# Mask preparation for the first row tile on GpSimd during the prologue

A Trainium2 kernel in raw Bass, reviewed for correctness before it was run.

## The reference

~~~python
import numpy as np
import jax
import jax.numpy as jnp
def _softmax(x, axis=-1):
    return jax.nn.softmax(x, axis=axis)
def _gelu(x):
    return jax.nn.gelu(x, approximate=True)
def _silu(x):
    return jax.nn.silu(x)
def _sigmoid(x):
    return jax.nn.sigmoid(x)
def _layernorm(x, axis=-1, eps=1e-05):
    m = jnp.mean(x, axis=axis, keepdims=True)
    v = jnp.var(x, axis=axis, keepdims=True)
    return (x - m) / jnp.sqrt(v + eps)
def _scatter_add(tgt, idx, src, axis=0):
    return tgt.at[idx].add(src)
def _segment_sum(src, seg, n):
    return jax.ops.segment_sum(src, seg, n)
kernel_name = 'mk_adj_preln_d1_adj_r2_d8f14c'
def setup_inputs(seed: int=0):
    np.random.seed(seed)
    _w = jnp.asarray
    def _rec_inputs():
        import jax
        import jax.numpy as jnp
        _gk = jax.random.key(seed)
        x = -0.0005207 + 1.001 * jax.random.normal(jax.random.fold_in(_gk, 1), (4096, 128), jnp.float32)
        _a = jax.random.bernoulli(jax.random.fold_in(_gk, 2), 0.000488281, (4096, 4096))
        _a = jnp.logical_or(_a, jnp.swapaxes(_a, -1, -2))
        _a = jnp.logical_or(_a, jnp.eye(4096, dtype=bool))
        adj = _a.astype(jnp.int32)
        return (x, adj)
    x, adj = _rec_inputs()
    def _L0_gnn_setup():
        import jax, jax.numpy as jnp
        import numpy as np
        N = 4096
        D_IN = 128
        D_OUT = 128
        NEG_INF = -9000000000000000.0
        key = jax.random.key(seed)
        k1, k2, k3, k4 = jax.random.split(key, 4)
        node_features = jax.random.normal(k1, (N, D_IN), dtype=jnp.float32)
        adjacency_matrix = jax.random.randint(k2, (N, N), 0, 2, dtype=jnp.int32)
        W = jax.random.normal(k3, (D_OUT, D_IN), dtype=jnp.float32) / np.sqrt(D_IN)
        b_W = jnp.zeros((D_OUT,), dtype=jnp.float32)
        a_vec = jax.random.normal(k4, (2 * D_OUT,), dtype=jnp.float32) / np.sqrt(2 * D_OUT)
        b_a = jnp.zeros((1,), dtype=jnp.float32)
        return {'node_features': node_features, 'adjacency_matrix': adjacency_matrix, 'W': W, 'b_W': b_W, 'a_vec': a_vec, 'b_a': b_a}
    _L0_gnn_all = _L0_gnn_setup()
    _L0_gnn_in = {k: v for k, v in _L0_gnn_all.items() if k in ('W', 'b_W', 'a_vec', 'b_a')}
    del _L0_gnn_all
    return {'x': x, 'adj': adj, 'L0_gnn_W': _L0_gnn_in['W'], 'L0_gnn_b_W': _L0_gnn_in['b_W'], 'L0_gnn_a_vec': _L0_gnn_in['a_vec'], 'L0_gnn_b_a': _L0_gnn_in['b_a']}
def reference(x, adj, L0_gnn_W, L0_gnn_b_W, L0_gnn_a_vec, L0_gnn_b_a):
    import jax
    import jax.numpy as jnp
    def _L0_gnn_ref(node_features, adjacency_matrix, W, b_W, a_vec, b_a):
        import jax, jax.numpy as jnp
        import numpy as np
        N = 4096
        D_IN = 128
        D_OUT = 128
        NEG_INF = -9000000000000000.0
        h = node_features @ W.T + b_W
        a1, a2 = (a_vec[:D_OUT], a_vec[D_OUT:])
        e = (h @ a1)[:, None] + (h @ a2)[None, :] + b_a[0]
        e = jnp.where(e > 0, e, 0.2 * e)
        scores = jnp.where(adjacency_matrix > 0, e, jnp.float32(NEG_INF))
        attention = jax.nn.softmax(scores, axis=1)
        h_prime = attention @ h
        return h_prime
    h = jnp.maximum(_layernorm(x, axis=-1), 0.0)
    x = x + _L0_gnn_ref(h, adj, L0_gnn_W, L0_gnn_b_W, L0_gnn_a_vec, L0_gnn_b_a)
    return x
_drawn_inputs = setup_inputs
def setup_inputs(seed=0):
    import zlib
    import numpy as np
    out = dict(_drawn_inputs(seed))
    spreads = {'L0_gnn_b_W': (0.0, 0.1)}
    factors = {}
    for name, (base, spread) in spreads.items():
        noise = np.random.default_rng([zlib.crc32(name.encode()), seed]).standard_normal(out[name].shape)
        drawn = base * np.exp(spread * noise) if base else spread * noise
        out[name] = jnp.asarray(drawn.astype(out[name].dtype))
    for name, factor in factors.items():
        out[name] = (out[name] * factor).astype(out[name].dtype)
    return out
~~~

## The kernel before

This version passed the check below.

~~~python
import math
from contextlib import ExitStack
import concourse.bass as bass
from concourse import mybir
P = 128
ALU = mybir.AluOpType
ACT = mybir.ActivationFunctionType
F32 = mybir.dt.float32
I32 = mybir.dt.int32
BF16 = mybir.dt.bfloat16
F16 = mybir.dt.float16
AX_X = mybir.AxisListType.X
AX_XY = mybir.AxisListType.XY
RMAX = bass.bass_isa.ReduceOp.max
LN_EPS = 1e-5
SLOPE = 0.2
NEG_INF = -9e15
LOW_SCALE = 2048.0
SHIFT = 11 * math.log(2.0)
SHIFT_MAX = 2.75
SPREAD_MAX = 12.0
def gat_layer_kernel(nc, x, adj, W, b_W, a_vec, b_a, out):
    N, DIN = x.shape
    DOUT = W.shape[0]
    assert DIN == P and DOUT == P and N % P == 0
    NT = N // P
    NF = DOUT + 1
    BT = 8
    BC = BT * P
    NB = N // BC
    QC = N // 2
    PER = 2
    NIT = NT // PER
    LEAD = 2
    AHEAD = 3
    CT = 4
    NCH = NT // CT
    STEPS = 8
    with ExitStack() as ctx:
        def sb(name, shape, dt):
            return ctx.enter_context(nc.sbuf_tensor(name, shape, dt))
        def sem(name):
            return ctx.enter_context(nc.semaphore(name))
        adj_sb = sb("adj_sb", [P, 2 * PER, QC], I32)
        sgn = sb("sgn", [P, PER, N], BF16)
        code = sb("code", [P, PER, N], BF16)
        t_row = sb("t_row", [P, N], F32)
        ct = sb("ct", [P, 4, BC], F16)
        dt_ = sb("dt_", [P, 4, BC], F16)
        U = sb("U", [P, NT, 2 * NF], F16)
        V = sb("V", [P, NT, 2 * NF], F16)
        H = sb("H", [P, NT, NF], F32)
        x_sb = sb("x_sb", [P, NT, DIN], F32)
        Z = sb("Z", [P, NT, NF], F32)
        hT = sb("hT", [P, CT * P * 2], F32)
        fin = sb("fin", [P, PER, 2, 2 * NF], F32)
        mix = sb("mix", [P, PER, 3, DOUT], F32)
        Wn = sb("Wn", [P, DIN], F32)
        WT = sb("WT", [P, DOUT + 2], F32)
        a_sb = sb("a_sb", [P, 2], F32)
        b_col = sb("b_col", [P, 1], F32)
        b_row = sb("b_row", [P, DOUT], F32)
        ba_row = sb("ba_row", [P, 1], F32)
        ident = sb("ident", [P, P], F32)
        identb = sb("identb", [P, P], BF16)
        ones = sb("ones", [P, P], F32)
        wa2 = sb("wa2", [P, P], F32)
        bbc = sb("bbc", [P, P], F32)
        stats = sb("stats", [P, NT, 6], F32)
        mv = sb("mv", [P, NT, 2], F32)
        rstd = sb("rstd", [P, 2, NT], F32)
        cc = sb("cc", [P, 2], F32)
        scol = sb("scol", [P, NT], F32)
        negs = sb("negs", [P, NT], F32)
        tcol = sb("tcol", [P, NT], F32)
        zz = sb("zz", [P, 4, NT], F32)
        ab = sb("ab", [P, 2, NT], F32)
        ew = sb("ew", [P, 4, NT], F32)
        tmx = sb("tmx", [P, 2, NCH], F32)
        tt = sb("tt", [P, 10], F32)
        gg = sb("gg", [P, 8], F32)
        den = sb("den", [P, NT], F32)
        rg = sb("rg", [P, NT], F32)
        low_unit = sb("low_unit", [P, DOUT], F32)
        rden = sb("rden", [P, NT], F32)
        bad = sb("bad", [P, NT + 4], F32)
        flag = sb("flag", [P, 1], I32)
        c_half = sb("c_half", [P, 1], F32)
        c_one = sb("c_one", [P, 1], F32)
        c_eps = sb("c_eps", [P, 1], F32)
        uf = sb("uf", [P, 2, CT, NF], F32)
        wsq = uf[:, 0, 0, 0:DIN]
        vf = sb("vf", [P, 2, CT, NF], F32)
        vd = sb("vd", [P, 2, CT, NF], F32)
        tx = sb("tx", [P, 3], F32)
        warm = sb("warm", [P, 1], F32)
        ps_t = ctx.enter_context(nc.psum_tensor("ps_t", [P, 4, 512], F32))
        ps_a = ctx.enter_context(nc.psum_tensor("ps_a", [P, 4, 512], F32))
        def tbank(i):
            return ps_t[:, i, :].bitcast(BF16)
        s_adj = [sem(f"s_adj{i}") for i in range(2 * PER)]
        s_x = [sem(f"s_x{i}") for i in range(NCH // 2)]
        s_w = sem("s_w")
        s_cst = sem("s_cst")
        s_bbc = sem("s_bbc")
        s_wsq = sem("s_wsq")
        s_wT = sem("s_wT")
        s_wTs = sem("s_wTs")
        s_wa = sem("s_wa")
        s_was = sem("s_was")
        s_dve = sem("s_dve")
        s_act = sem("s_act")
        s_pl = sem("s_pl")
        s_g = sem("s_g")
        s_var = sem("s_var")
        s_std = sem("s_std")
        s_xn = sem("s_xn")
        s_xT = sem("s_xT")
        s_hT = sem("s_hT")
        s_h = sem("s_h")
        s_hs = sem("s_hs")
        s_tr = sem("s_tr")
        s_z = sem("s_z")
        s_ew = sem("s_ew")
        u_low = sem("u_low")
        v_scaled = sem("v_scaled")
        v_high = sem("v_high")
        v_left = sem("v_left")
        v_low = sem("v_low")
        s_b = sem("s_b")
        s_R = sem("s_R")
        s_s = sem("s_s")
        s_gate = sem("s_gate")
        s_st = sem("s_st")
        s_hd = sem("s_hd")
        s_tp = sem("s_tp")
        s_neg = sem("s_neg")
        s_ab = sem("s_ab")
        s_idb = sem("s_idb")
        s_xb = sem("s_xb")
        sgn_ready = sem("sgn_ready")
        code_ready = sem("code_ready")
        tp_ready = sem("tp_ready")
        d_ready = sem("d_ready")
        c_ready = sem("c_ready")
        mm_done = sem("mm_done")
        fin_a = sem("fin_a")
        fin_b = sem("fin_b")
        s_den = sem("s_den")
        s_rden = sem("s_rden")
        s_rg = sem("s_rg")
        p_low = sem("p_low")
        p_sum = sem("p_sum")
        p_att = sem("p_att")
        res_ready = sem("res_ready")
        s_out = sem("s_out")
        s_bad = sem("s_bad")
        s_flag = sem("s_flag")
        g_adj = sem("g_adj")
        g_dve = sem("g_dve")
        g_sc = sem("g_sc")
        g_exp = sem("g_exp")
        g_tp = sem("g_tp")
        g_ev = sem("g_ev")
        g_mm = sem("g_mm")
        g_res = sem("g_res")
        g_out = sem("g_out")
        adj_t = adj.rearrange("(g p) n -> p g n", p=P)
        x_t = x.rearrange("(g p) d -> p g d", p=P)
        out_t = out.rearrange("(g p) d -> p g d", p=P)
        def chained(eng, s):
            count = [0]
            def step(ins):
                count[0] += 1
                ins.then_inc(s, 1)
                eng.wait_ge(s, count[0])
            return step
        with nc.Block() as block:
            def rounds(eng, body, first=1):
                for it in range(first):
                    body(it)
                with eng.Fori(first, NIT - 1) as it:
                    body(it)
                body(NIT - 1)
            def past(eng, s, it, per, value):
                if isinstance(it, int):
                    if per * it + value > 0:
                        eng.wait_ge(s, per * it + value)
                else:
                    eng.wait_ge(s, it * per + value)
            def last_round(it):
                return isinstance(it, int) and it == NIT - 1
            def hooked(step, before):
                def body(it):
                    for n in range(PER * NB):
                        if isinstance(it, int) and it == 0 and n in before:
                            before[n]()
                        step(it, n)
                return body
            def finish_step(k, stage):
                return NB * (k + 1) + LEAD + stage
            def finishes(it, n, stages, finish):
                for k in range(PER):
                    for stage in stages:
                        back, at = divmod(finish_step(k, stage), PER * NB)
                        if at == n and not (isinstance(it, int) and it < back):
                            finish(it - back, k, stage)
            def finishes_after(stages, finish):
                for k in range(PER):
                    for stage in stages:
                        if finish_step(k, stage) >= PER * NB:
                            finish(NIT - 1, k, stage)
            @block.sync
            def _(sp):
                def load_x(c):
                    r = slice(2 * c * CT, 2 * (c + 1) * CT)
                    sp.dma_start(x_sb[:, r, :], x_t[:, r, :]).then_inc(s_x[c], 16)
                load_x(0)
                sp.dma_start(Wn[:], W).then_inc(s_w, 16)
                for k in range(2):
                    sp.dma_start(a_sb[:, k:k + 1], a_vec[k * P:(k + 1) * P].rearrange("(p a) -> p a", a=1)
                                 ).then_inc(s_w, 16)
                sp.dma_start(b_col[:], b_W.rearrange("(p a) -> p a", a=1)).then_inc(s_w, 16)
                for c in range(1, NCH // 2):
                    load_x(c)
                sp.dma_start(ba_row[:], b_a.rearrange("(a n) -> a n", a=1).to_broadcast([P, 1])).then_inc(s_b, 16)
                sp.dma_start(b_row[:], b_W.rearrange("(a n) -> a n", a=1).to_broadcast([P, DOUT])).then_inc(s_b, 16)
                for h in range(2 * PER):
                    sp.dma_start(adj_sb[:, h, :],
                                 adj_t[:, h // 2, (h % 2) * QC:(h % 2 + 1) * QC]).then_inc(s_adj[h], 16)
                def load(it):
                    tile = [sp.snap(it * PER + k) if not isinstance(it, int) else it * PER + k for k in range(PER)]
                    for h in range(2 * PER):
                        past(sp, sgn_ready, it, 2 * PER, h + 1 - 2 * PER)
                        sp.dma_start(adj_sb[:, h:h + 1, :],
                                     adj_t[:, bass.ds(tile[h // 2], 1), (h % 2) * QC:(h % 2 + 1) * QC]
                                     ).then_inc(s_adj[h], 16)
                def store(it):
                    first = it * PER if isinstance(it, int) else sp.snap(it * PER)
                    past(sp, res_ready, it, PER, PER)
                    sp.dma_start(out_t[:, bass.ds(first, PER), :],
                                 Z[:, bass.ds(first, PER), 0:DOUT]).then_inc(s_out, 16)
                load(1)
                with sp.Fori(2, NIT) as it:
                    load(it)
                    store(it - 2)
                store(NIT - 2)
                store(NIT - 1)
                sp.wait_ge(s_out, 16 * NIT)
            @block.scalar
            def _(act):
                def signs(it, h):
                    past(act, s_adj[h], it, 16, 16)
                    past(act, code_ready, it, PER * NB, 2 * h + 2 - PER * NB)
                    nc.scalar.activation(sgn[:, h // 2, (h % 2) * QC:(h % 2 + 1) * QC], adj_sb[:, h, :], ACT.Sign,
                                         bias=c_half[:, 0:1]).then_inc(sgn_ready, 1)
                def c_part(it, n):
                    past(act, d_ready, it, PER * NB, n + 1)
                    past(act, mm_done, it, PER * NB, n + 1 - 4)
                    nc.scalar.activation(ct[:, n % 4, :], tbank(n % 4), ACT.Relu,
                                         bias=c_one[:, 0:1]).then_inc(c_ready, 1)
                def finish(it, k, stage):
                    past(act, mm_done, it, PER * NB, NB * (k + 1))
                    past(act, res_ready, it, PER, k + 1 - PER)
                    nc.scalar.activation(fin[:, k, 0, :], ps_a[:, 2 * k, 0:2 * NF], ACT.Copy,
                                         scale=ab[:, 0, bass.ds(it * PER + k, 1)]).then_inc(fin_a, 1)
                def relu_chunk(c):
                    act.wait_ge(s_xT, c + 1)
                    if c >= 2:
                        act.wait_ge(s_h, c - 1)
                    nc.scalar.activation(hT[:, (c % 2) * 512:(c % 2) * 512 + 512], ps_t[:, c % 2, :],
                                         ACT.Relu).then_inc(s_hT, 1)
                def take_chunk(c):
                    act.wait_ge(s_h, c + 1)
                    nc.scalar.activation(t_row[:, c * 512:(c + 1) * 512], ps_t[:, 2 + c % 2, :],
                                         ACT.Identity, bias=cc[:, 1:2]).then_inc(s_tr, 1)
                    act.wait_ge(s_st, c + 1)
                    k = 2 * (c % 2)
                    nc.scalar.activation(
                        H[:, c * CT:(c + 1) * CT, 0:DOUT].rearrange("p (k a) n -> p k a n", k=2),
                        ps_a[:, k:k + 2, 0:2 * (DOUT + 2)].rearrange("p k (a n) -> p k a n", a=2)[:, :, :, 0:DOUT],
                        ACT.Copy).then_inc(s_hs, 1)
                def high(c):
                    act.wait_ge(v_scaled, c + 1)
                    nc.scalar.activation(V[:, c * CT:(c + 1) * CT, 0:NF], vf[:, c % 2], ACT.Copy).then_inc(v_high, 1)
                def low(c):
                    act.wait_ge(v_left, c + 1)
                    nc.scalar.activation(V[:, c * CT:(c + 1) * CT, NF:2 * NF], vd[:, c % 2], ACT.Copy,
                                         scale=LOW_SCALE).then_inc(v_low, 1)
                act.wait_ge(s_cst, 1)
                act.wait_ge(s_wsq, 1)
                nc.scalar.activation(gg[:, 1:2], gg[:, 0:1], ACT.Sqrt).then_inc(s_wsq, 1)
                act.wait_ge(s_var, NCH // 2)
                nc.scalar.activation(rstd[:, 0, :], mv[:, :, 1], ACT.Sqrt, bias=c_eps[:, 0:1]).then_inc(s_std, 1)
                nc.scalar.activation(warm[:], c_half[:], ACT.Exp)
                def weights(q):
                    r = slice(2 * CT * q, 2 * CT * (q + 1))
                    if q == 0:
                        act.wait_ge(s_R, 1)
                    act.wait_ge(s_st, 2 * q + 2)
                    nc.scalar.activation(ew[:, 0, r], tcol[:, r], ACT.Exp, bias=tt[:, 2:3]).then_inc(s_ew, 1)
                    nc.scalar.activation(ew[:, 1, r], tcol[:, r], ACT.Exp, bias=tt[:, 3:4],
                                         scale=SLOPE).then_inc(s_ew, 1)
                def row_factors():
                    act.wait_ge(s_z, 2)
                    nc.scalar.activation(ab[:, 0, :], zz[:, 1, :], ACT.Exp)
                    nc.scalar.activation(ab[:, 1, :], zz[:, 3, :], ACT.Exp).then_inc(s_ab, 1)
                relu_chunk(0)
                act.wait_ge(s_was, 3)
                for c in range(NCH):
                    if c + 1 < NCH:
                        relu_chunk(c + 1)
                    take_chunk(c)
                    if c % 2 == 1:
                        weights(c // 2)
                    elif c >= 2:
                        signs(0, c // 2 - 1)
                    if 2 <= c < NCH - 1:
                        high(c - 2)
                    if 3 <= c < NCH - 1:
                        low(c - 3)
                signs(0, 3)
                def split_v(*pieces):
                    for kind, c in pieces:
                        kind(c)
                before = {
                    0: lambda: split_v((high, 5), (low, 4)),
                    1: lambda: split_v((high, 6), (low, 5)),
                    2: lambda: split_v((high, 7), (low, 6), (low, 7)),
                    3: row_factors,
                }
                def step(it, n):
                    if n % 2 == 0 and not (isinstance(it, int) and it == 0 and n == 0):
                        h = n // 2 + AHEAD
                        if h < 2 * PER:
                            signs(it, h)
                        elif not last_round(it):
                            signs(it + 1, h - 2 * PER)
                    c_part(it, n)
                    finishes(it, n, [0], finish)
                rounds(act, hooked(step, before), first=2)
                finishes_after([0], finish)
            @block.vector
            def _(dve):
                step_ = chained(dve, s_dve)
                def codes(it, n):
                    past(dve, sgn_ready, it, 2 * PER, n // 2 + 1)
                    past(dve, tp_ready, it, PER * NB, n + 1 - PER * NB)
                    r = slice((n % NB) * BC, (n % NB + 1) * BC)
                    nc.vector.scalar_tensor_tensor(code[:, n // NB, r], t_row[:, r],
                                                   negs[:, bass.ds(it * PER + n // NB, 1)],
                                                   sgn[:, n // NB, r], ALU.is_gt, ALU.add).then_inc(code_ready, 1)
                def d_part(it, n):
                    past(dve, tp_ready, it, PER * NB, n + 1)
                    past(dve, mm_done, it, PER * NB, n + 1 - 4)
                    nc.vector.tensor_scalar(dt_[:, n % 4, :], tbank(n % 4), 1.0, None,
                                            ALU.is_equal).then_inc(d_ready, 1)
                def finish(it, k, stage):
                    g = bass.ds(it * PER + k, 1)
                    if stage == 1:
                        past(dve, fin_a, it, PER, k + 1)
                        nc.vector.scalar_tensor_tensor(fin[:, k, 1, :], ps_a[:, 2 * k + 1, 0:2 * NF],
                                                       ab[:, 1, g], fin[:, k, 0, :],
                                                       ALU.mult, ALU.add).then_inc(fin_b, 1)
                    elif stage == 2:
                        past(dve, fin_b, it, PER, k + 1)
                        nc.vector.scalar_tensor_tensor(den[:, g], fin[:, k, 1, 2 * NF - 1:2 * NF], 1.0 / LOW_SCALE,
                                                       fin[:, k, 1, DOUT:NF], ALU.mult, ALU.add).then_inc(s_den, 1)
                    elif stage == 3:
                        past(dve, s_den, it, PER, k + 1)
                        nc.vector.reciprocal(rden[:, g], den[:, g]).then_inc(s_rden, 1)
                    else:
                        past(dve, s_rden, it, PER, k + 1)
                        nc.vector.tensor_scalar(rg[:, g], rden[:, g], gg[:, 3:4], None,
                                                ALU.mult).then_inc(s_rg, 1)
                def statistics(q):
                    dve.wait_ge(s_x[q], 16)
                    for g in range(2 * CT * q, 2 * CT * (q + 1)):
                        last = nc.vector.bn_stats(stats[:, g, :], x_sb[:, g, :])
                    step_(last)
                    for g in range(2 * CT * q, 2 * CT * (q + 1)):
                        last = nc.vector.bn_aggr(mv[:, g, :], stats[:, g, :])
                    last.then_inc(s_var, 1)
                def normalise(c):
                    for g in range(c * CT, (c + 1) * CT):
                        last = nc.vector.tensor_scalar(Z[:, g, 0:DIN], x_sb[:, g, :], mv[:, g, 0:1],
                                                       rstd[:, 1, g:g + 1], ALU.subtract, ALU.mult)
                    last.then_inc(s_xn, 1)
                def s_and_t(c):
                    k = 2 * (c % 2)
                    r = slice(c * CT, (c + 1) * CT)
                    v = ps_a[:, k:k + 2, 0:2 * (DOUT + 2)].rearrange("p k (a n) -> p k a n", a=2)
                    dve.wait_ge(s_h, c + 1)
                    nc.vector.tensor_scalar(scol[:, r].rearrange("p (k a) -> p k a", k=2), v[:, :, :, DOUT],
                                            cc[:, 0:1], None, ALU.add).then_inc(s_s, 1)
                    nc.vector.tensor_scalar(tcol[:, r].rearrange("p (k a) -> p k a", k=2), v[:, :, :, DOUT + 1],
                                            cc[:, 1:2], None, ALU.add).then_inc(s_st, 1)
                    dve.wait_ge(s_s, c + 1)
                    nc.vector.tensor_scalar(negs[:, r], scol[:, r], -1.0, None, ALU.mult).then_inc(s_neg, 1)
                def split_u(c):
                    r = slice(c * CT, (c + 1) * CT)
                    dve.wait_ge(s_ew, 2 * (c // 2) + 2)
                    dve.wait_ge(s_hs, c + 1)
                    step_(nc.vector.tensor_tensor(uf[:, 0], H[:, r, :],
                                                  ew[:, 0, r].to_broadcast([P, CT, NF]), ALU.mult))
                    step_(nc.vector.tensor_copy(U[:, r, 0:NF], uf[:, 0]))
                    if c >= 1:
                        dve.wait_ge(u_low, c)
                    step_(nc.vector.tensor_tensor(uf[:, 1], uf[:, 0], U[:, r, 0:NF], ALU.subtract))
                    nc.vector.tensor_scalar(U[:, r, NF:2 * NF], uf[:, 1], LOW_SCALE, None, ALU.mult).then_inc(u_low, 1)
                statistics(0)
                dve.wait_ge(s_w, 64)
                step_(nc.vector.tensor_tensor(wsq, Wn[:], Wn[:], ALU.mult))
                nc.vector.tensor_reduce(gg[:, 0:1], wsq, AX_X, ALU.add).then_inc(s_wsq, 1)
                dve.wait_ge(s_cst, 1)
                nc.vector.tensor_scalar(bbc[:], ones[:], b_col[:, 0:1], None, ALU.mult).then_inc(s_bbc, 1)
                nc.vector.tensor_scalar(H[:, :, DOUT], ones[:, 0:NT], 1.0, None, ALU.mult).then_inc(s_hd, 1)
                statistics(1)
                dve.wait_ge(s_wsq, 2)
                nc.vector.tensor_scalar(gg[:, 2:3], gg[:, 1:2], 1.01 * float(DIN) ** 0.5, 1e-30,
                                        ALU.mult, ALU.max).then_inc(s_g, 1)
                statistics(2)
                statistics(3)
                dve.wait_ge(s_std, 1)
                step_(nc.vector.reciprocal(rstd[:, 1, :], rstd[:, 0, :]))
                normalise(0)
                dve.wait_ge(s_g, 2)
                step_(nc.vector.reciprocal(gg[:, 6:7], gg[:, 3:4]))
                dve.wait_ge(s_wT, 1)
                nc.vector.tensor_scalar(WT[:, 0:DOUT], ps_a[:, 0, 0:DOUT], gg[:, 6:7], None, ALU.mult).then_inc(s_wTs, 1)
                dve.wait_ge(s_wa, 1)
                nc.vector.tensor_copy(WT[:, DOUT:DOUT + 2], ps_a[:, 1, 0:2]).then_inc(s_was, 1)
                nc.vector.tensor_scalar(wa2[:], ones[:], ps_a[:, 1, 1:2], None, ALU.mult).then_inc(s_was, 1)
                step_(nc.vector.tensor_copy(cc[:], ps_a[:, 2, 0:2]))
                dve.wait_ge(s_b, 32)
                nc.vector.tensor_tensor(cc[:, 0:1], cc[:, 0:1], ba_row[:], ALU.add).then_inc(s_was, 1)
                dve.wait_ge(s_was, 3)
                normalise(1)
                normalise(2)
                def scale_point():
                    dve.wait_ge(s_tp, 2)
                    nc.vector.tensor_scalar(tt[:, 2:3], tx[:, 0:1], -1.0, SHIFT, ALU.mult, ALU.add)
                    nc.vector.tensor_scalar(tt[:, 3:4], tx[:, 0:1], -SLOPE, SHIFT, ALU.mult, ALU.add).then_inc(s_R, 1)
                for c in range(NCH):
                    if c + 3 < NCH:
                        normalise(c + 3)
                    s_and_t(c)
                    if c == 0:
                        dve.wait_ge(s_st, 1)
                        nc.vector.tensor_reduce(tt[:, 0:1], tcol[:, 0:CT], AX_X, ALU.max).then_inc(s_tp, 1)
                    if c == 1:
                        scale_point()
                    if c in (3, 5, 7):
                        split_u(c - 3)
                        split_u(c - 2)
                    if c in (4, 6):
                        dve.wait_ge(s_neg, 1)
                        dve.wait_ge(s_tr, c - 2)
                        codes(0, c // 2 - 2)
                dve.wait_ge(s_st, NCH)
                nc.vector.tensor_reduce(tt[:, 4:5], tcol[:], AX_X, ALU.max)
                nc.vector.tensor_reduce(tt[:, 5:6], tcol[:], AX_X, ALU.min, negate=True).then_inc(s_tp, 1)
                dve.wait_ge(s_neg, NCH)
                dve.wait_ge(s_tr, NCH)
                def row_exponents():
                    dve.wait_ge(s_tp, 4)
                    step_(nc.vector.tensor_tensor(tt[:, 6:7], tx[:, 1:2], tx[:, 0:1], ALU.subtract))
                    nc.vector.tensor_scalar(tt[:, 7:8], tt[:, 6:7], SLOPE, None, ALU.mult)
                    nc.vector.tensor_tensor(tt[:, 8:9], tx[:, 1:2], tx[:, 2:3], ALU.add)
                    nc.vector.tensor_scalar(zz[:, 0, :], scol[:], tx[:, 1:2], 1.0 - SLOPE, ALU.add, ALU.mult)
                    step_(nc.vector.tensor_scalar(zz[:, 2, :], scol[:], tx[:, 1:2], SLOPE - 1.0, ALU.add, ALU.mult))
                    nc.vector.tensor_scalar(zz[:, 1, :], zz[:, 0, :], 0.0, tt[:, 6:7], ALU.min,
                                            ALU.subtract).then_inc(s_z, 1)
                    nc.vector.tensor_scalar(zz[:, 3, :], zz[:, 2, :], 0.0, tt[:, 7:8], ALU.min,
                                            ALU.subtract).then_inc(s_z, 1)
                    nc.vector.tensor_scalar(bad[:, NT:NT + 1], tt[:, 8:9], SPREAD_MAX, -1.0, ALU.is_le, ALU.mult)
                    nc.vector.tensor_scalar(bad[:, NT + 1:NT + 2], tt[:, 6:7], SHIFT_MAX, -1.0, ALU.is_le,
                                            ALU.mult).then_inc(s_gate, 1)
                def step(it, n):
                    if n + LEAD < PER * NB:
                        codes(it, n + LEAD)
                    elif not last_round(it):
                        codes(it + 1, n + LEAD - PER * NB)
                    d_part(it, n)
                    finishes(it, n, [1, 2, 3, 4], finish)
                before = {1: lambda: split_u(6), 2: lambda: (split_u(7), row_exponents())}
                rounds(dve, hooked(step, before))
                finishes_after([1, 2, 3, 4], finish)
                dve.wait_ge(s_den, NT)
                dve.wait_ge(s_gate, 1)
                nc.vector.tensor_scalar(bad[:, 0:NT], den[:], 0.0, -1.0, ALU.is_gt, ALU.mult).then_inc(s_bad, 1)
                dve.wait_ge(s_bad, 1)
                nc.vector.tensor_reduce(bad[:, NT + 2:NT + 3], bad[:, 0:NT + 2], AX_X, ALU.max).then_inc(s_bad, 1)
                dve.wait_ge(s_bad, 3)
                nc.vector.tensor_scalar(flag[:], bad[:, NT + 3:NT + 4], 1.0, None, ALU.add).then_inc(s_flag, 1)
            @block.gpsimd
            def _(pool):
                step = chained(pool, s_pl)
                nc.gpsimd.memset(ones[:], 1.0)
                nc.gpsimd.memset(c_half[:], -0.5)
                nc.gpsimd.memset(c_one[:], -1.0)
                nc.gpsimd.memset(c_eps[:], LN_EPS)
                step(nc.gpsimd.memset(ident[:], 0.0))
                nc.gpsimd.affine_select(out=ident[:], in_=ident[:], compare_op=ALU.not_equal, fill=1.0,
                                        base=0, pattern=[[-1, P]], channel_multiplier=1).then_inc(s_cst, 1)
                pool.wait_ge(s_cst, 1)
                nc.gpsimd.tensor_copy(identb[:], ident[:]).then_inc(s_idb, 1)
                nc.gpsimd.memset(low_unit[:], 1.0 / LOW_SCALE).then_inc(s_idb, 1)
                pool.wait_ge(s_g, 1)
                nc.gpsimd.partition_all_reduce(gg[:, 3:4], gg[:, 2:3], P, RMAX).then_inc(s_g, 1)
                pool.wait_ge(s_tp, 1)
                nc.gpsimd.partition_all_reduce(tx[:, 0:1], tt[:, 0:1], P, RMAX).then_inc(s_tp, 1)
                def scale_v(c):
                    r = slice(c * CT, (c + 1) * CT)
                    pool.wait_ge(s_ew, 2 * (c // 2) + 2)
                    pool.wait_ge(s_hs, c + 1)
                    if c >= 2:
                        pool.wait_ge(v_left, c - 1)
                    nc.gpsimd.tensor_tensor(vf[:, c % 2], H[:, r, :],
                                            ew[:, 1, r].to_broadcast([P, CT, NF]), ALU.mult).then_inc(v_scaled, 1)
                def left_v(c):
                    pool.wait_ge(v_high, c + 1)
                    if c >= 2:
                        pool.wait_ge(v_low, c - 1)
                    nc.gpsimd.tensor_tensor(vd[:, c % 2], vf[:, c % 2], V[:, c * CT:(c + 1) * CT, 0:NF],
                                            ALU.subtract).then_inc(v_left, 1)
                pool.wait_ge(s_hd, 1)
                scale_v(0)
                for c in range(NCH):
                    if c + 1 < NCH:
                        scale_v(c + 1)
                    left_v(c)
                pool.wait_ge(s_tp, 3)
                nc.gpsimd.partition_all_reduce(tx[:, 1:3], tt[:, 4:6], P, RMAX).then_inc(s_tp, 1)
                pool.wait_ge(s_xn, NCH)
                pool.wait_ge(s_b, 32)
                for q in range(NCH // 2):
                    r = slice(2 * CT * q, 2 * CT * (q + 1))
                    nc.gpsimd.tensor_tensor(x_sb[:, r, :], x_sb[:, r, :],
                                            b_row[:].rearrange("p (a n) -> p a n", a=1).to_broadcast([P, 2 * CT, DIN]),
                                            ALU.add).then_inc(s_xb, 1)
                pool.wait_ge(s_idb, 2)
                pool.wait_ge(s_xb, NCH // 2)
                with pool.Fori(0, NIT) as it:
                    for k in range(PER):
                        g = bass.ds(it * PER + k, 1)
                        pool.wait_ge(fin_b, it * PER + k + 1)
                        nc.gpsimd.tensor_tensor(mix[:, k, 0, :], fin[:, k, 1, NF:2 * NF - 1], low_unit[:],
                                                ALU.mult).then_inc(p_low, 1)
                        pool.wait_ge(p_low, it * PER + k + 1)
                        nc.gpsimd.tensor_tensor(mix[:, k, 1, :], mix[:, k, 0, :],
                                                fin[:, k, 1, 0:DOUT], ALU.add).then_inc(p_sum, 1)
                        pool.wait_ge(p_sum, it * PER + k + 1)
                        pool.wait_ge(s_rg, it * PER + k + 1)
                        nc.gpsimd.tensor_tensor(mix[:, k, 2, :], mix[:, k, 1, :],
                                                rg[:, g].to_broadcast([P, DOUT]), ALU.mult).then_inc(p_att, 1)
                        pool.wait_ge(p_att, it * PER + k + 1)
                        nc.gpsimd.tensor_tensor(Z[:, g, 0:DOUT], mix[:, k, 2:3, :], x_sb[:, g, :],
                                                ALU.add).then_inc(res_ready, 1)
                pool.wait_ge(s_bad, 2)
                nc.gpsimd.partition_all_reduce(bad[:, NT + 3:NT + 4], bad[:, NT + 2:NT + 3], P,
                                               RMAX).then_inc(s_bad, 1)
            @block.tensor
            def _(pe):
                def transposes(it, n):
                    past(pe, code_ready, it, PER * NB, n + 1)
                    past(pe, c_ready, it, PER * NB, n + 1 - 4)
                    for j in range(BT):
                        col = (n % NB) * BC + j * P
                        ins = nc.tensor.transpose(tbank(n % 4)[:, j * P:(j + 1) * P],
                                                  code[:, n // NB, col:col + P], identb[:])
                    ins.then_inc(tp_ready, 1)
                def products(it, n):
                    k = n // NB
                    past(pe, c_ready, it, PER * NB, n + 1)
                    if isinstance(it, int) and it == 0 and n < NB:
                        pe.wait_ge(u_low, 2 * n + 2)
                        pe.wait_ge(v_low, 2 * n + 2)
                    if n % NB == 0:
                        past(pe, fin_b, it, PER, k + 1 - PER)
                    for j in range(BT):
                        jt = (n % NB) * BT + j
                        for m, (part, data) in enumerate(((ct, U), (dt_, V))):
                            ins = nc.tensor.matmul(ps_a[:, 2 * k + m, 0:2 * NF], part[:, n % 4, j * P:(j + 1) * P],
                                                   data[:, jt, :], start=(jt == 0), stop=(jt == NT - 1))
                    ins.then_inc(mm_done, 1)
                pe.wait_ge(s_cst, 1)
                pe.wait_ge(s_w, 64)
                nc.tensor.transpose(ps_a[:, 0, 0:P], Wn[:], ident[:]).then_inc(s_wT, 1)
                pe.wait_ge(s_bbc, 1)
                nc.tensor.matmul(ps_a[:, 1, 0:2], Wn[:], a_sb[:], start=True, stop=True)
                nc.tensor.matmul(ps_a[:, 2, 0:2], bbc[:], a_sb[:], start=True, stop=True).then_inc(s_wa, 1)
                def turn_chunk(c):
                    pe.wait_ge(s_xn, c + 1)
                    if c >= 2:
                        pe.wait_ge(s_hT, c - 1)
                    for j in range(CT):
                        last = nc.tensor.transpose(ps_t[:, c % 2, j * P:(j + 1) * P],
                                                   Z[:, c * CT + j, 0:DIN], ident[:])
                    last.then_inc(s_xT, 1)
                turn_chunk(0)
                pe.wait_ge(s_was, 3)
                pe.wait_ge(s_wTs, 1)
                for c in range(NCH):
                    if c + 1 < NCH:
                        turn_chunk(c + 1)
                    pe.wait_ge(s_hT, c + 1)
                    if c >= 2:
                        pe.wait_ge(s_hs, c - 1)
                        pe.wait_ge(s_tr, c - 1)
                    h = hT[:, (c % 2) * 512:(c % 2) * 512 + 512]
                    for j in range(CT):
                        at = (j % 2) * (DOUT + 2)
                        nc.tensor.matmul(ps_a[:, 2 * (c % 2) + j // 2, at:at + DOUT + 2],
                                         h[:, j * P:(j + 1) * P], WT[:], start=(j % 2 == 0), stop=(j % 2 == 1),
                                         skip_group_check=True)
                    nc.tensor.matmul(ps_t[:, 2 + c % 2, :], wa2[:], h, start=True, stop=True).then_inc(s_h, 1)
                pe.wait_ge(s_idb, 2)
                pe.wait_ge(s_tr, NCH)
                pe.wait_ge(s_hs, NCH)
                def step(it, n):
                    if n + LEAD < PER * NB:
                        transposes(it, n + LEAD)
                    elif not last_round(it):
                        transposes(it + 1, n + LEAD - PER * NB)
                    products(it, n)
                for n in range(LEAD):
                    transposes(0, n)
                rounds(pe, hooked(step, {}))
        with nc.Block() as block:
            halves = [adj_sb[:, 0:2, :].rearrange("p a n -> p (a n)"),
                      adj_sb[:, 2:4, :].rearrange("p a n -> p (a n)").bitcast(F32),
                      sgn[:, :, :].rearrange("p a n -> p (a n)").bitcast(F32)]
            conn, score, keep = halves
            pT = hT
            acc = ps_a[:, 0, 0:NF]
            def needed(eng):
                return eng.value_load(flag[0:1, 0:1], min_val=0, max_val=1)
            @block.gpsimd
            def _(pool):
                with pool.If(needed(pool) > 0):
                    with pool.Fori(0, NT) as g:
                        pool.dma_start(conn, adj_t[:, bass.ds(g, 1), :]).then_inc(g_adj, 16)
                        pool.wait_ge(g_res, g + 1)
                        pool.dma_start(out_t[:, bass.ds(g, 1), :], Z[:, bass.ds(g, 1), 0:DOUT]).then_inc(g_out, 16)
                        pool.wait_ge(g_out, g * 16 + 16)
            @block.vector
            def _(dve):
                with dve.If(needed(dve) > 0):
                    with dve.Fori(0, NT) as g:
                        g1 = bass.ds(g, 1)
                        done = [0]
                        def step(ins):
                            done[0] += 1
                            ins.then_inc(g_dve, 1)
                            dve.wait_ge(g_dve, g * STEPS + done[0])
                        dve.wait_ge(g_adj, g * 16 + 16)
                        step(nc.vector.tensor_scalar(score, t_row[:], scol[:, g1], None, ALU.add))
                        step(nc.vector.scalar_tensor_tensor(score, score, SLOPE, score, ALU.mult, ALU.max))
                        step(nc.vector.tensor_scalar(keep, conn, 0.0, None, ALU.is_gt))
                        step(nc.vector.tensor_tensor(score, score, keep, ALU.mult))
                        step(nc.vector.tensor_scalar(keep, keep, -1.0, -NEG_INF, ALU.add, ALU.mult))
                        step(nc.vector.tensor_tensor(score, score, keep, ALU.add))
                        nc.vector.tensor_reduce(tt[:, 9:10], score, AX_X, ALU.max, negate=True).then_inc(g_sc, 1)
                        dve.wait_ge(g_mm, g * (NT // 4) + NT // 4)
                        step(nc.vector.reciprocal(rden[:, g1], den[:, g1]))
                        step(nc.vector.tensor_scalar(rg[:, g1], rden[:, g1], gg[:, 3:4], None, ALU.mult))
                        nc.vector.scalar_tensor_tensor(Z[:, g1, 0:DOUT], ps_a[:, 0:1, 0:DOUT], rg[:, g1],
                                                       x_sb[:, g1, :], ALU.mult, ALU.add).then_inc(g_res, 1)
                        assert done[0] == STEPS
            @block.scalar
            def _(act):
                with act.If(needed(act) > 0):
                    with act.Fori(0, NT) as g:
                        act.wait_ge(g_sc, g + 1)
                        nc.scalar.activation(keep, score, ACT.Exp, bias=tt[:, 9:10],
                                             accum_out=den[:, bass.ds(g, 1)]).then_inc(g_exp, 1)
                        for q in range(NT // 4):
                            act.wait_ge(g_tp, g * (NT // 4) + q + 1)
                            nc.scalar.activation(pT[:, 0:512], ps_t[:, 0, :], ACT.Copy).then_inc(g_ev, 1)
                            act.wait_ge(g_mm, g * (NT // 4) + q + 1)
            @block.tensor
            def _(pe):
                with pe.If(needed(pe) > 0):
                    with pe.Fori(0, NT) as g:
                        pe.wait_ge(g_exp, g + 1)
                        for q in range(NT // 4):
                            for j in range(4):
                                ins = nc.tensor.transpose(ps_t[:, 0, j * P:(j + 1) * P],
                                                          keep[:, (4 * q + j) * P:(4 * q + j + 1) * P], ident[:])
                            ins.then_inc(g_tp, 1)
                            pe.wait_ge(g_ev, g * (NT // 4) + q + 1)
                            for j in range(4):
                                jt = 4 * q + j
                                ins = nc.tensor.matmul(acc[:, 0:DOUT], pT[:, j * P:(j + 1) * P], H[:, jt, 0:DOUT],
                                                       start=(jt == 0), stop=(jt == NT - 1))
                            ins.then_inc(g_mm, 1)
                        pe.wait_ge(g_res, g + 1)
_INS = ["x", "adj", "L0_gnn_W", "L0_gnn_b_W", "L0_gnn_a_vec", "L0_gnn_b_a"]
def kernel(**inputs):
    import numpy as np
    import concourse.bacc as bacc
    from concourse.bass_utils import run_bass_kernel_spmd
    nc = bacc.Bacc("TRN2", target_bir_lowering=False, num_devices=1)
    arrays, args = {}, []
    for name in _INS:
        a = np.ascontiguousarray(inputs[name])
        arrays[f"in_{name}"] = a
        args.append(nc.dram_tensor(f"in_{name}", a.shape, mybir.dt.from_np(a.dtype), kind="ExternalInput").ap())
    out = nc.dram_tensor("out", arrays["in_x"].shape, mybir.dt.float32, kind="ExternalOutput").ap()
    gat_layer_kernel(nc, *args, out)
    r = run_bass_kernel_spmd(nc, [arrays], core_ids=[0])
    return r.results[0]["out"]
~~~

## The change

GpSimd has slack between its first all-reduce (the weight scale) and its second (the maximum of the first t chunk). The change uses that slack to turn both halves of the first adjacency tile into mask values in `sgn`, as twice the result of `adj > 0`. Each half waits for its adjacency load on `s_adj[h]` and is announced on `sgn_ready`, so the code stage and the next adjacency load can go ahead early.

~~~diff
--- before.py
+++ after.py
@@ -507,8 +507,12 @@
                 nc.gpsimd.tensor_copy(identb[:], ident[:]).then_inc(s_idb, 1)
                 nc.gpsimd.memset(low_unit[:], 1.0 / LOW_SCALE).then_inc(s_idb, 1)
                 pool.wait_ge(s_g, 1)
                 nc.gpsimd.partition_all_reduce(gg[:, 3:4], gg[:, 2:3], P, RMAX).then_inc(s_g, 1)
+                for h in range(2):
+                    pool.wait_ge(s_adj[h], 16)
+                    nc.gpsimd.tensor_scalar(sgn[:, 0, h * QC:(h + 1) * QC], adj_sb[:, h, :], 0.0, 2.0,
+                                            ALU.is_gt, ALU.mult).then_inc(sgn_ready, 1)
                 pool.wait_ge(s_tp, 1)
                 nc.gpsimd.partition_all_reduce(tx[:, 0:1], tt[:, 0:1], P, RMAX).then_inc(s_tp, 1)
                 def scale_v(c):
                     r = slice(c * CT, (c + 1) * CT)
~~~

## The check

The check is the build for the chip, then a run in the instruction-level simulator with its race detector on. The run must end, and the outputs must be finite and agree with the reference within bounds. The ways it can end:

A. it passes
B. a data race: two accesses to the same memory (SBUF, PSUM or DRAM) that nothing orders, a PSUM bank conflict among them
C. a semaphore race: a wait that different increments can meet, or an increment or clear that is not ordered with a wait and can change what the wait sees
D. deadlock or hang: instructions wait on each other for ever, whether the build finds the cycle, the simulator stops, or the run times out
E. NaN or inf turns up in an output or on the way
F. wrong values: finite, but they differ from the reference by more than the check allows
G. a read of memory that was never written or still holds another tile's data, or an access out of bounds
H. the build refuses the kernel: no space, an operand or instruction that the hardware rules do not allow, or a check of the builder such as low-precision accumulation
I. the chip stops the program with an error

## The review, before the run

**Counts on `sgn_ready` (least trust).** Before the change only ScalarE increments it, once per `signs(it, h)`, so value 4·it + h + 1 means that half (it, h) has been read out of `adj_sb` and written to `sgn`. GpSimd now adds two increments. ScalarE keeps all of its own: `signs(0, c // 2 - 1)` at c = 2, 4, 6, then `signs(0, 3)`. No wait threshold moved, so every wait passes two halves early.

**Consumer 1, the SP load.** `past(sp, sgn_ready, it, 2 * PER, h + 1 - 2 * PER)` protects `adj_sb[:, h]` before it is loaded again.
- For `load(1)`, h = 0 the threshold is 4 + 1 − 4 = 1, and GpSimd's first increment meets it. SP then starts the DMA of tile 2 into `adj_sb[:, 0]`.
- ScalarE reads the same bytes in `signs(0, 0)`, only at c = 2. That comes after `weights(0)` waited on `s_R`, which itself comes after GpSimd's second all-reduce.
- ScalarE's own guard, `past(act, s_adj[h], it, 16, 16)`, asks only for 16. The first load satisfies it and it says nothing about the second.
- No line makes the DMA wait for ScalarE's read. Half 1 is the same at threshold 2.
- For h = 2 the threshold is 3, which GpSimd's two plus `signs(0, 0)` meet, while `signs(0, 2)` comes at c = 6.
- Inside the SP `Fori` the offset of two persists.

If the DMA lands first, rows 0–127 are masked with tile 2's adjacency, so values are at risk too.

**Consumer 2, `codes` on VectorE.** Its wait is also weakened, but other chains cover the reads.
- `codes(0, 0)` at c = 4 follows `s_and_t(4)`, which needs `s_h` ≥ 5. That needs `relu_chunk(4)`, which ScalarE issues after `signs(0, 0)`.
- Half 1 is read after `s_h` ≥ 8, hence after `relu_chunk(7)` and `signs(0, 1)`.
- Half 2 is read after `dve.wait_ge(s_tr, NCH)`, hence after `take_chunk(7)` and `signs(0, 2)`.
- Half 3 is read after `row_exponents`, which waits on `s_tp` ≥ 4, hence on `left_v(7)`, `high(7)` and `signs(0, 3)`.
- In steady state, `codes` number G+2 follows `d_part(G-1)`, which follows `transposes(G-1)`. PE issues that after `products(G-4)`, which waited for `c_part(G-4)`. The needed `signs` sits at ScalarE step G−4 or G−5, just before it.

**`sgn`, two writers.** GpSimd's write precedes its second all-reduce in order. That all-reduce gives `s_tp` = 2, then `scale_point` gives `s_R`, then `weights(0)`, then `signs(0, 0)`. The two writes are ordered if one engine's instructions complete in order. The passing version already relied on this for `ones` and `c_half` behind `s_cst`. The Trainium skill (GPSIMD Engine Reference) warns that the Q7 cores do not wait for each other between instructions, which leaves some doubt.

**Semaphore order.** By the same chain, GpSimd's two increments come before all of ScalarE's. The meaning of the count is wrong, but which increment meets each wait is determined. Semaphores with several incrementing engines, such as `s_tp` and `s_g`, already passed.

**Mask values.** GpSimd writes 0/2 where `codes` expects −1/+1. `is_gt` plus 0/2 gives 0..3, which would break `is_equal 1` and Relu(x − 1). ScalarE overwrites these values before any read, so they do not matter by themselves.

**Hang.** GpSimd's new waits are on DMAs issued without conditions, and extra increments only release waits sooner. No cycle.

**Build and bounds.** The operands are SBUF only, 128 partitions by 2048 on both sides, int32 in and bf16 out, with immediate scalars. The slices stay inside `sgn` and `adj_sb`, and the source is written before the read (`pool.wait_ge(s_adj[h], 16)`). The op form on GpSimd is a small risk.

The failing pair is the DMA write of `adj_sb[:, 0]` against ScalarE's Sign read of it.

A 0.02, B 0.76, C 0.13, D 0.01, E 0.01, F 0.04, G 0.00, H 0.03, I 0.00
Forecast: B

## The result

The version failed with a data race.

~~~text
RaceCondition: Single-core race (core 0)
READ(adj_sb) without proper synchronization with prior op WRITE(adj_sb) that updates s_adj0 to 32, but this READ only waited on s_adj0 >= 16. The prior op is SDMA packets on HWDGE queue of SP (qSPDynamicHW) engines 0,1,2,3,4,5,6,7,8,9,10,11,12,13,14,15 (#14 on engine 0).
Prior Instruction I-67 :  SP DMACopy wait:S[sgn_ready]>=1 out=[dt.int32@adj_sb_set:[[8192, 128], [1, 2048]]] in=[dt.int32@in_adj_set+1048576:[[4096, 128], [1, 2048]]] queue=qSPDynamicHW mode=Copy oob_is_err=True cce_op=AluOpType.bypass single_packet=False ant_dge_precooked=True  update:S[s_adj0]+=16
Current Instruction I-176 : ACT Activation wait:S[s_adj0]>=16 out=[dt.bfloat16@sgn_set:[[8192, 128], [1, 2048]]] in=[dt.int32@adj_sb_set:[[8192, 128], [1, 2048]], dt.float32@c_half_set:[[1, 128], [1, 1]], 1, 0] func=ActivationFunctionType.Sign  update:S[sgn_ready]++1
~~~

## The repair

A later version passed the same check. Against the failing version:

~~~diff
--- before.py
+++ after.py
@@ -287,12 +287,10 @@
                     act.wait_ge(v_left, c + 1)
                     nc.scalar.activation(V[:, c * CT:(c + 1) * CT, NF:2 * NF], vd[:, c % 2], ACT.Copy,
                                          scale=LOW_SCALE).then_inc(v_low, 1)
-                act.wait_ge(s_cst, 1)
-                act.wait_ge(s_wsq, 1)
-                nc.scalar.activation(gg[:, 1:2], gg[:, 0:1], ACT.Sqrt).then_inc(s_wsq, 1)
-                act.wait_ge(s_var, NCH // 2)
-                nc.scalar.activation(rstd[:, 0, :], mv[:, :, 1], ACT.Sqrt, bias=c_eps[:, 0:1]).then_inc(s_std, 1)
-                nc.scalar.activation(warm[:], c_half[:], ACT.Exp)
+                def std(q):
+                    r = slice(2 * CT * q, 2 * CT * (q + 1))
+                    act.wait_ge(s_var, q + 1)
+                    nc.scalar.activation(rstd[:, 0, r], mv[:, r, 1], ACT.Sqrt, bias=c_eps[:, 0:1]).then_inc(s_std, 1)
                 def weights(q):
                     r = slice(2 * CT * q, 2 * CT * (q + 1))
                     if q == 0:
@@ -305,21 +303,32 @@
                     act.wait_ge(s_z, 2)
                     nc.scalar.activation(ab[:, 0, :], zz[:, 1, :], ACT.Exp)
                     nc.scalar.activation(ab[:, 1, :], zz[:, 3, :], ACT.Exp).then_inc(s_ab, 1)
+                act.wait_ge(s_cst, 1)
+                std(0)
+                act.wait_ge(s_wsq, 1)
+                nc.scalar.activation(gg[:, 1:2], gg[:, 0:1], ACT.Sqrt).then_inc(s_wsq, 1)
                 relu_chunk(0)
                 act.wait_ge(s_was, 3)
+                after = {
+                    2: [(high, 0)],
+                    3: [(weights, 1), (high, 1), (low, 0)],
+                    4: [(lambda h: signs(0, h), 0), (high, 2), (low, 1)],
+                    5: [(weights, 2), (high, 3), (low, 2)],
+                    6: [(lambda h: signs(0, h), 1), (high, 4), (low, 3)],
+                    7: [(weights, 3), (lambda h: signs(0, h), 2)],
+                }
                 for c in range(NCH):
+                    if c == 0:
+                        std(1)
                     if c + 1 < NCH:
                         relu_chunk(c + 1)
                     take_chunk(c)
-                    if c % 2 == 1:
-                        weights(c // 2)
-                    elif c >= 2:
-                        signs(0, c // 2 - 1)
-                    if 2 <= c < NCH - 1:
-                        high(c - 2)
-                    if 3 <= c < NCH - 1:
-                        low(c - 3)
-                signs(0, 3)
+                    if c < 2:
+                        std(c + 2)
+                    if c == 1:
+                        weights(0)
+                    for piece, at in after.get(c, []):
+                        piece(at)
                 def split_v(*pieces):
                     for kind, c in pieces:
                         kind(c)
@@ -330,7 +339,7 @@
                     3: row_factors,
                 }
                 def step(it, n):
-                    if n % 2 == 0 and not (isinstance(it, int) and it == 0 and n == 0):
+                    if n % 2 == 0:
                         h = n // 2 + AHEAD
                         if h < 2 * PER:
                             signs(it, h)
@@ -381,6 +390,10 @@
                     for g in range(2 * CT * q, 2 * CT * (q + 1)):
                         last = nc.vector.bn_aggr(mv[:, g, :], stats[:, g, :])
                     last.then_inc(s_var, 1)
+                def inverse(q):
+                    r = slice(2 * CT * q, 2 * CT * (q + 1))
+                    dve.wait_ge(s_std, q + 1)
+                    step_(nc.vector.reciprocal(rstd[:, 1, r], rstd[:, 0, r]))
                 def normalise(c):
                     for g in range(c * CT, (c + 1) * CT):
                         last = nc.vector.tensor_scalar(Z[:, g, 0:DIN], x_sb[:, g, :], mv[:, g, 0:1],
@@ -415,15 +428,12 @@
                 dve.wait_ge(s_cst, 1)
                 nc.vector.tensor_scalar(bbc[:], ones[:], b_col[:, 0:1], None, ALU.mult).then_inc(s_bbc, 1)
                 nc.vector.tensor_scalar(H[:, :, DOUT], ones[:, 0:NT], 1.0, None, ALU.mult).then_inc(s_hd, 1)
-                statistics(1)
+                inverse(0)
+                normalise(0)
                 dve.wait_ge(s_wsq, 2)
                 nc.vector.tensor_scalar(gg[:, 2:3], gg[:, 1:2], 1.01 * float(DIN) ** 0.5, 1e-30,
                                         ALU.mult, ALU.max).then_inc(s_g, 1)
-                statistics(2)
-                statistics(3)
-                dve.wait_ge(s_std, 1)
-                step_(nc.vector.reciprocal(rstd[:, 1, :], rstd[:, 0, :]))
-                normalise(0)
+                normalise(1)
                 dve.wait_ge(s_g, 2)
                 step_(nc.vector.reciprocal(gg[:, 6:7], gg[:, 3:4]))
                 dve.wait_ge(s_wT, 1)
@@ -435,28 +445,49 @@
                 dve.wait_ge(s_b, 32)
                 nc.vector.tensor_tensor(cc[:, 0:1], cc[:, 0:1], ba_row[:], ALU.add).then_inc(s_was, 1)
                 dve.wait_ge(s_was, 3)
-                normalise(1)
-                normalise(2)
                 def scale_point():
                     dve.wait_ge(s_tp, 2)
                     nc.vector.tensor_scalar(tt[:, 2:3], tx[:, 0:1], -1.0, SHIFT, ALU.mult, ALU.add)
                     nc.vector.tensor_scalar(tt[:, 3:4], tx[:, 0:1], -SLOPE, SHIFT, ALU.mult, ALU.add).then_inc(s_R, 1)
-                for c in range(NCH):
-                    if c + 3 < NCH:
-                        normalise(c + 3)
-                    s_and_t(c)
-                    if c == 0:
-                        dve.wait_ge(s_st, 1)
-                        nc.vector.tensor_reduce(tt[:, 0:1], tcol[:, 0:CT], AX_X, ALU.max).then_inc(s_tp, 1)
-                    if c == 1:
-                        scale_point()
-                    if c in (3, 5, 7):
-                        split_u(c - 3)
-                        split_u(c - 2)
-                    if c in (4, 6):
-                        dve.wait_ge(s_neg, 1)
-                        dve.wait_ge(s_tr, c - 2)
-                        codes(0, c // 2 - 2)
+                def batch_codes(n):
+                    dve.wait_ge(s_neg, 1)
+                    dve.wait_ge(s_tr, 2 * n + 2)
+                    codes(0, n)
+                def first_maximum():
+                    dve.wait_ge(s_st, 1)
+                    nc.vector.tensor_reduce(tt[:, 0:1], tcol[:, 0:CT], AX_X, ALU.max).then_inc(s_tp, 1)
+                def rest(q):
+                    statistics(q)
+                    inverse(q)
+                def both(c):
+                    normalise(c)
+                    normalise(c + 1)
+                rest(1)
+                both(2)
+                s_and_t(0)
+                first_maximum()
+                statistics(2)
+                s_and_t(1)
+                scale_point()
+                inverse(2)
+                both(4)
+                statistics(3)
+                s_and_t(2)
+                inverse(3)
+                both(6)
+                split_u(0)
+                s_and_t(3)
+                split_u(1)
+                s_and_t(4)
+                split_u(2)
+                s_and_t(5)
+                split_u(3)
+                batch_codes(0)
+                s_and_t(6)
+                split_u(4)
+                batch_codes(1)
+                s_and_t(7)
+                split_u(5)
                 dve.wait_ge(s_st, NCH)
                 nc.vector.tensor_reduce(tt[:, 4:5], tcol[:], AX_X, ALU.max)
                 nc.vector.tensor_reduce(tt[:, 5:6], tcol[:], AX_X, ALU.min, negate=True).then_inc(s_tp, 1)
@@ -508,10 +539,6 @@
                 nc.gpsimd.memset(low_unit[:], 1.0 / LOW_SCALE).then_inc(s_idb, 1)
                 pool.wait_ge(s_g, 1)
                 nc.gpsimd.partition_all_reduce(gg[:, 3:4], gg[:, 2:3], P, RMAX).then_inc(s_g, 1)
-                for h in range(2):
-                    pool.wait_ge(s_adj[h], 16)
-                    nc.gpsimd.tensor_scalar(sgn[:, 0, h * QC:(h + 1) * QC], adj_sb[:, h, :], 0.0, 2.0,
-                                            ALU.is_gt, ALU.mult).then_inc(sgn_ready, 1)
                 pool.wait_ge(s_tp, 1)
                 nc.gpsimd.partition_all_reduce(tx[:, 0:1], tt[:, 0:1], P, RMAX).then_inc(s_tp, 1)
                 def scale_v(c):
~~~

## Which parts matter

Each of these was run through the same check:

- only the part of the repair at lines 290 to 295 (from `act.wait_ge(s_cst, 1)`) of the failing version: deadlocked ("DeadlockException: Deadlock detected! / simulate(): machine quiescent with 36 timeline(s) still parked — deadlock: /   core 0 I-1061: parked on SemWait { wait: SyncWait { sync_type: semaphore, id: 119, ant_name: Some("s_g"), wait_mode: sem_ge_imm, wait_value: Some(1), wait_reg: None }, receive_overhead_ns: 35 }")
- only the part of the repair at lines 422 to 439 (from `statistics(2)`) of the failing version: read memory that it had not written, or went out of bounds ("RuntimeError: Attempt to read data for sbuf tensor rstd (id: 33) accessed memory that's uninitialized")
- the repair without its part at lines 308 to 322 (from `relu_chunk(0)`) of the failing version: deadlocked ("DeadlockException: Deadlock detected! / simulate(): machine quiescent with 29 timeline(s) still parked — deadlock: /   core 0 I-1072: parked on SemWait { wait: SyncWait { sync_type: semaphore, id: 119, ant_name: Some("s_g"), wait_mode: sem_ge_imm, wait_value: Some(1), wait_reg: None }, receive_overhead_ns: 35 }")
- the repair without its part at lines 418 to 418 (from `statistics(1)`) of the failing version: read memory that it had not written, or went out of bounds ("RuntimeError: Attempt to read data for sbuf tensor rstd (id: 33) accessed memory that's uninitialized")
- the repair without its part at lines 422 to 439 (from `statistics(2)`) of the failing version: read memory that it had not written, or went out of bounds ("RuntimeError: Attempt to read data for sbuf tensor rstd (id: 33) accessed memory that's partially uninitialized")
- the repair without its part at lines 444 to 514 (from `for c in range(NCH):`) of the failing version: read memory that it had not written, or went out of bounds ("RuntimeError: Attempt to read data for sbuf tensor mv (id: 32) accessed memory that's uninitialized")

## Why

**The fault.** The new GpSimd loop ends each half with `.then_inc(sgn_ready, 1)`. ScalarE still runs every `signs(it, h)`, and each of those also ends with `.then_inc(sgn_ready, 1)`. No wait was moved. The count used to mean "this many halves have been read out of `adj_sb` by ScalarE". It now runs two ahead of that.

**How the message comes about.**
- SP guards the refill of `adj_sb` with `past(sp, sgn_ready, it, 2 * PER, h + 1 - 2 * PER)`. For `load(1)` with h = 0 this is 4·1 + 0 + 1 − 4 = 1.
- The printed DMA waits on `S[sgn_ready]>=1` and reads at offset 1048576 = 2·128·4096. That is row tile 2, so it is the h = 0 copy of `load(1)`.
- GpSimd's first increment meets this wait. SP then overwrites `adj_sb[:, 0]` and raises `s_adj[0]` to 32.
- ScalarE reads the same bytes in `signs(0, 0)`, which it issues only in trip c = 2 of its chunk loop. That is after `weights(0)` at c = 1, whose `act.wait_ge(s_R, 1)` depends on GpSimd's second all-reduce. GpSimd's increments therefore come first.
- The read's own guard is `past(act, s_adj[h], it, 16, 16)`, which is 16 for it = 0. The first load meets it. It orders the read after the first load and against nothing in the second.

So neither wait orders the second DMA against the Sign read, which is what the tool prints: the write takes `s_adj0` to 32 and the read waited only for 16.

**What the repair does.** The deletion of the four GpSimd lines after the first all-reduce removes the fault. `sgn_ready` can then reach 1 only when `signs(0, 0)` has completed, so the refill again waits for the read. This is a cure, because the missing order is restored. Deleting just those four lines gives back the version before the change, which passed the same check, so the deletion alone is enough.

**What has nothing to do with it.** The rest of the repair reorders the prologue: `std`, `inverse`, split statistics, and the `after` table. ScalarE still issues each half of the first round once. `signs(0, 0)` to `signs(0, 2)` come from `after`, and `signs(0, 3)` comes from the first step now that `if n % 2 == 0:` no longer skips n = 0. The wait in SP and the wait in `signs` are unchanged.

The runs of parts show only that these pieces depend on one another.
- In the two deadlocks the Sqrt on `gg`, which raises `s_wsq` to 2, is gone. In VectorE's code `dve.wait_ge(s_wsq, 2)` stands before the first increment of `s_g`, and GpSimd parks at `pool.wait_ge(s_g, 1)`.
- The four runs that stop on uninitialised `rstd` or `mv` have lost or mismatched the producer and the reader of those statistics.

None of these runs isolates the GpSimd lines.

**Not settled.** The repair with the GpSimd block kept was not run. By the code it would still race, since GpSimd's increments would still meet SP's wait, and `signs(0, 0)` moves later, to c = 4. The detector stopped at its first report, so the refills of later halves, the two writers of `sgn`, and the final values are untested. Giving these two halves to GpSimd alone would mean dropping ScalarE's `signs(0, 0)` and `signs(0, 1)` and writing −1/+1 in place of 0/2, because `codes` adds `sgn` to a 0/1 comparison (not run).

## On a chip

Yes, it could do harm: if the refill lands before or during ScalarE's Sign read, rows 0–127 are masked, wholly or in part, with the adjacency of row tile 2 over columns 0–2047, and no check in the code looks at the mask. This rests on the code, where no wait holds the DMA back until that read is done, and on the Trainium skill ("Trainium Architecture — The Big Picture"), which says engines run independently and unsynchronised access to the same memory is a real hazard. No chip run is shown.

## The review in hindsight

The review forecast B and named the exact pair the tool printed: the DMA write of `adj_sb[:, 0]` against ScalarE's Sign read. The deciding step was to fix what the count on `sgn_ready` stood for before the change, observe that "No wait threshold moved", and put numbers into SP's wait (4 + 1 − 4 = 1). It then tested the other guard and found that `s_adj[h]` at 16 "says nothing about the second" load. Those two thresholds, 1 and 16, are the ones in the message.

It also separated the two consumers of the count. It traced the `codes` reads through other chains, so the weakened `sgn_ready` wait there was not mistaken for the failure. Its closure of the two writers of `sgn` depends on instructions completing in order on one engine. It said so, and the run, which stopped at the `adj_sb` pair, neither confirms nor refutes it. The possible wrong values it mentioned were likewise never reached.

## What to carry to other kernels

When a change adds an increment to an existing semaphore, write down what each count means and recompute every wait on it with numbers. A second producer that leaves the first in place can make old thresholds pass early. A semaphore that announces data to one reader may also be the permission to overwrite a source buffer, so check the refill as well as the consumer. A "load arrived" wait that the first load already satisfies gives no protection against the next load into the same buffer.
